# Reordered first-phase prologue: constants on their own semaphore, second token tile's layer norm brought forward, weight splits moved later

A Trainium2 kernel in raw Bass, reviewed for correctness before it was run.

## The reference

~~~python
import numpy as np
import jax
import jax.numpy as jnp
def _softmax(x, axis=-1):
    return jax.nn.softmax(x, axis=axis)
def _gelu(x):
    return jax.nn.gelu(x, approximate=True)
def _silu(x):
    return jax.nn.silu(x)
def _sigmoid(x):
    return jax.nn.sigmoid(x)
def _layernorm(x, axis=-1, eps=1e-05):
    m = jnp.mean(x, axis=axis, keepdims=True)
    v = jnp.var(x, axis=axis, keepdims=True)
    return (x - m) / jnp.sqrt(v + eps)
def _scatter_add(tgt, idx, src, axis=0):
    return tgt.at[idx].add(src)
def _segment_sum(src, seg, n):
    return jax.ops.segment_sum(src, seg, n)
kernel_name = 'mk_macaron_d1_jaxref_r2_b2fbbc'
def setup_inputs(seed: int=0):
    np.random.seed(seed)
    _w = jnp.asarray
    def _L0_attn_setup():
        import jax, jax.numpy as jnp
        import numpy as np
        B, S, D, H, DFF = (4, 1024, 512, 16, 2048)
        HD = D // H
        def rmsnorm(x, scale, eps=1e-06):
            var = jnp.mean(jnp.square(x), axis=-1, keepdims=True)
            return x * jax.lax.rsqrt(var + eps) * scale
        def gdn_attention(x, wq, bq, wk, bk, wv, bv, wbeta, bbeta, wo, bo):
            b, s, _ = x.shape
            q = (x @ wq + bq).reshape(b, s, H, HD)
            k = (x @ wk + bk).reshape(b, s, H, HD)
            v = (x @ wv + bv).reshape(b, s, H, HD)
            k = k / (jnp.linalg.norm(k, axis=-1, keepdims=True) + 1e-06)
            beta = jax.nn.sigmoid(x @ wbeta + bbeta)[..., None]
            q = jnp.transpose(q, (1, 0, 2, 3))
            k = jnp.transpose(k, (1, 0, 2, 3))
            v = jnp.transpose(v, (1, 0, 2, 3))
            beta = jnp.transpose(beta, (1, 0, 2, 3))
            def _step(Sm, inputs):
                q_t, k_t, v_t, beta_t = inputs
                Sk = jnp.einsum('bhde,bhe->bhd', Sm, k_t)
                delta = v_t - Sk
                Sm = Sm + beta_t[..., None] * jnp.einsum('bhd,bhe->bhde', delta, k_t)
                o_t = jnp.einsum('bhde,bhe->bhd', Sm, q_t)
                return (Sm, o_t)
            S0 = jnp.zeros((b, H, HD, HD), x.dtype)
            _, outputs = jax.lax.scan(_step, S0, (q, k, v, beta))
            outputs = jnp.transpose(outputs, (1, 0, 2, 3)).reshape(b, s, D)
            return outputs @ wo + bo
        key = jax.random.key(seed)
        ks = jax.random.split(key, 16)
        s = 1.0 / np.sqrt(D)
        inp = {'x': jax.random.normal(ks[0], (B, S, D), jnp.float32), 'wq': jax.random.normal(ks[1], (D, D), jnp.float32) * s, 'bq': jnp.zeros((D,), jnp.float32), 'wk': jax.random.normal(ks[2], (D, D), jnp.float32) * s, 'bk': jnp.zeros((D,), jnp.float32), 'wv': jax.random.normal(ks[3], (D, D), jnp.float32) * s, 'bv': jnp.zeros((D,), jnp.float32), 'wbeta': jax.random.normal(ks[4], (D, H), jnp.float32) * s, 'bbeta': jnp.zeros((H,), jnp.float32), 'wo': jax.random.normal(ks[5], (D, D), jnp.float32) * s, 'bo': jnp.zeros((D,), jnp.float32), 'w1': jax.random.normal(ks[6], (D, DFF), jnp.float32) * s, 'b1': jnp.zeros((DFF,), jnp.float32), 'w2': jax.random.normal(ks[7], (DFF, D), jnp.float32) * (1.0 / np.sqrt(DFF)), 'b2': jnp.zeros((D,), jnp.float32), 'ln1_scale': jnp.ones((D,), jnp.float32), 'ln2_scale': jnp.ones((D,), jnp.float32)}
        return inp
    _L0_attn_in = _L0_attn_setup()
    def _L0_ffn_setup():
        import jax, jax.numpy as jnp
        import numpy as np
        D_MODEL = 512
        M = 64
        INNER = 16
        key = jax.random.key(seed)
        ks = jax.random.split(key, 9)
        def init(k, shape, fan_in):
            bound = 1.0 / np.sqrt(fan_in)
            return jax.random.uniform(k, shape, jnp.float32, -bound, bound)
        x = jax.random.normal(ks[0], (16, 2048, D_MODEL), dtype=jnp.float32)
        Win = init(ks[1], (D_MODEL, M), D_MODEL)
        bin_ = init(ks[2], (M,), D_MODEL)
        W1 = init(ks[3], (M, INNER), 1)
        b1 = init(ks[4], (M, INNER), 1)
        W2 = init(ks[5], (M, INNER), INNER)
        b2 = init(ks[6], (M,), INNER)
        Wout = init(ks[7], (M, D_MODEL), M)
        bout = init(ks[8], (D_MODEL,), M)
        return {'x': x, 'Win': Win, 'bin_': bin_, 'W1': W1, 'b1': b1, 'W2': W2, 'b2': b2, 'Wout': Wout, 'bout': bout}
    _L0_ffn_in = _L0_ffn_setup()
    _d = {'L0_attn_x': _L0_attn_in['x'], 'L0_attn_wq': _L0_attn_in['wq'], 'L0_attn_bq': _L0_attn_in['bq'], 'L0_attn_wk': _L0_attn_in['wk'], 'L0_attn_bk': _L0_attn_in['bk'], 'L0_attn_wv': _L0_attn_in['wv'], 'L0_attn_bv': _L0_attn_in['bv'], 'L0_attn_wbeta': _L0_attn_in['wbeta'], 'L0_attn_bbeta': _L0_attn_in['bbeta'], 'L0_attn_wo': _L0_attn_in['wo'], 'L0_attn_bo': _L0_attn_in['bo'], 'L0_attn_w1': _L0_attn_in['w1'], 'L0_attn_b1': _L0_attn_in['b1'], 'L0_attn_w2': _L0_attn_in['w2'], 'L0_attn_b2': _L0_attn_in['b2'], 'L0_attn_ln1_scale': _L0_attn_in['ln1_scale'], 'L0_attn_ln2_scale': _L0_attn_in['ln2_scale'], 'L0_ffn_Win': _L0_ffn_in['Win'], 'L0_ffn_bin_': _L0_ffn_in['bin_'], 'L0_ffn_W1': _L0_ffn_in['W1'], 'L0_ffn_b1': _L0_ffn_in['b1'], 'L0_ffn_W2': _L0_ffn_in['W2'], 'L0_ffn_b2': _L0_ffn_in['b2'], 'L0_ffn_Wout': _L0_ffn_in['Wout'], 'L0_ffn_bout': _L0_ffn_in['bout']}
    _x0 = _d['L0_attn_x']
    _d['L0_attn_x'] = jax.random.normal(jax.random.fold_in(jax.random.key(seed), 1), (1, 8192, 512), dtype=_x0.dtype)
    del _x0
    return _d
def reference(L0_attn_x, L0_attn_wq, L0_attn_bq, L0_attn_wk, L0_attn_bk, L0_attn_wv, L0_attn_bv, L0_attn_wbeta, L0_attn_bbeta, L0_attn_wo, L0_attn_bo, L0_attn_w1, L0_attn_b1, L0_attn_w2, L0_attn_b2, L0_attn_ln1_scale, L0_attn_ln2_scale, L0_ffn_Win, L0_ffn_bin_, L0_ffn_W1, L0_ffn_b1, L0_ffn_W2, L0_ffn_b2, L0_ffn_Wout, L0_ffn_bout):
    def _L0_attn_ref(x, wq, bq, wk, bk, wv, bv, wbeta, bbeta, wo, bo, w1, b1, w2, b2, ln1_scale, ln2_scale):
        import jax, jax.numpy as jnp
        import numpy as np
        B, S, D, H, DFF = (4, 1024, 512, 16, 2048)
        HD = D // H
        def rmsnorm(x, scale, eps=1e-06):
            var = jnp.mean(jnp.square(x), axis=-1, keepdims=True)
            return x * jax.lax.rsqrt(var + eps) * scale
        def gdn_attention(x, wq, bq, wk, bk, wv, bv, wbeta, bbeta, wo, bo):
            b, s, _ = x.shape
            q = (x @ wq + bq).reshape(b, s, H, HD)
            k = (x @ wk + bk).reshape(b, s, H, HD)
            v = (x @ wv + bv).reshape(b, s, H, HD)
            k = k / (jnp.linalg.norm(k, axis=-1, keepdims=True) + 1e-06)
            beta = jax.nn.sigmoid(x @ wbeta + bbeta)[..., None]
            q = jnp.transpose(q, (1, 0, 2, 3))
            k = jnp.transpose(k, (1, 0, 2, 3))
            v = jnp.transpose(v, (1, 0, 2, 3))
            beta = jnp.transpose(beta, (1, 0, 2, 3))
            def _step(Sm, inputs):
                q_t, k_t, v_t, beta_t = inputs
                Sk = jnp.einsum('bhde,bhe->bhd', Sm, k_t)
                delta = v_t - Sk
                Sm = Sm + beta_t[..., None] * jnp.einsum('bhd,bhe->bhde', delta, k_t)
                o_t = jnp.einsum('bhde,bhe->bhd', Sm, q_t)
                return (Sm, o_t)
            S0 = jnp.zeros((b, H, HD, HD), x.dtype)
            _, outputs = jax.lax.scan(_step, S0, (q, k, v, beta))
            outputs = jnp.transpose(outputs, (1, 0, 2, 3)).reshape(b, s, D)
            return outputs @ wo + bo
        residual = x
        h = rmsnorm(x, ln1_scale)
        h = gdn_attention(h, wq, bq, wk, bk, wv, bv, wbeta, bbeta, wo, bo)
        x = h + residual
        residual = x
        h = rmsnorm(x, ln2_scale)
        h = jax.nn.gelu(h @ w1 + b1) @ w2 + b2
        return h + residual
    def _L0_ffn_ref(x, Win, bin_, W1, b1, W2, b2, Wout, bout):
        import jax, jax.numpy as jnp
        import numpy as np
        D_MODEL = 512
        M = 64
        INNER = 16
        s = jnp.einsum('btd,dm->btm', x, Win) + bin_
        h = jax.nn.relu(s[..., None] * W1 + b1)
        g = jnp.einsum('btmh,mh->btm', h, W2) + b2
        out = jnp.einsum('btm,md->btd', g, Wout) + bout
        return out
    x = L0_attn_x
    x = x + 0.5 * _L0_ffn_ref(_layernorm(x, axis=-1), L0_ffn_Win, L0_ffn_bin_, L0_ffn_W1, L0_ffn_b1, L0_ffn_W2, L0_ffn_b2, L0_ffn_Wout, L0_ffn_bout)
    x = x + _L0_attn_ref(_layernorm(x, axis=-1), L0_attn_wq, L0_attn_bq, L0_attn_wk, L0_attn_bk, L0_attn_wv, L0_attn_bv, L0_attn_wbeta, L0_attn_bbeta, L0_attn_wo, L0_attn_bo, L0_attn_w1, L0_attn_b1, L0_attn_w2, L0_attn_b2, L0_attn_ln1_scale, L0_attn_ln2_scale)
    x = x + 0.5 * _L0_ffn_ref(_layernorm(x, axis=-1), L0_ffn_Win, L0_ffn_bin_, L0_ffn_W1, L0_ffn_b1, L0_ffn_W2, L0_ffn_b2, L0_ffn_Wout, L0_ffn_bout)
    return x
_drawn_inputs = setup_inputs
def setup_inputs(seed=0):
    import zlib
    import numpy as np
    out = dict(_drawn_inputs(seed))
    spreads = {'L0_attn_bq': (0.0, 0.1),
     'L0_attn_bk': (0.0, 0.1),
     'L0_attn_bv': (0.0, 0.1),
     'L0_attn_bbeta': (0.0, 0.284),
     'L0_attn_bo': (0.0, 0.386),
     'L0_attn_b1': (0.0, 0.551),
     'L0_attn_b2': (0.0, 0.358),
     'L0_attn_ln1_scale': (1.0, 0.2),
     'L0_attn_ln2_scale': (1.0, 0.566)}
    factors = {'L0_ffn_bin_': 8.0}
    for name, (base, spread) in spreads.items():
        noise = np.random.default_rng([zlib.crc32(name.encode()), seed]).standard_normal(out[name].shape)
        drawn = base * np.exp(spread * noise) if base else spread * noise
        out[name] = jnp.asarray(drawn.astype(out[name].dtype))
    for name, factor in factors.items():
        out[name] = (out[name] * factor).astype(out[name].dtype)
    return out
~~~

## The kernel before

This version passed the check below.

Parts that the change does not touch are left out, as marked.

~~~python
from contextlib import ExitStack
import concourse.bass as bass
import concourse.mybir as mybir
import numpy as np
F32 = mybir.dt.float32
F32R = mybir.dt.float32r
ALU = mybir.AluOpType
ACT = mybir.ActivationFunctionType
AX = mybir.AxisListType
P = 128
D = 512
NF = D // P
HEADS, HD = 16, 32
GROUPS = HEADS // 4
DFF = 2048
NM = DFF // P
TOK = 512
NB = TOK // P
SUP = 1024
CH = 32
NC = SUP // CH
NU = GROUPS * NC
TC = TOK // CH
TU = GROUPS * TC
K2, V2, Q2, P2, B2 = range(5)
WIDE = 2 * CH
LN_EPS, RMS_EPS, NORM_EPS = 1e-5, 1e-6, 1e-6
SHORT = {"allow_slow_non_contiguous": True}
C_ID, C_GM, C_POW, C_END = 0, 128, 192, 204
# ... lines 30 to 40 left out
PROJ = [("b", 0)] + [(k, g4) for g4 in range(GROUPS) for k in ("v", "q", "k")]
PROJ_AT = {kg: j for j, kg in enumerate(PROJ)}
KINDS = ("v", "q", "k")
H_BANK, X_BANK, WIN_BANK = (3, 4, 5), (3, 4, 3, 4), 5
NG = 2 * GROUPS
# ... lines 46 to 64 left out
def macaron(nc, a, consts, out, x1_d, z_d, heads_d, lt_d, xt_d):
    T = a["L0_attn_x"].shape[1]
    NT, NS = T // TOK, T // SUP
    CHUNKS = NS * NC
    NBLK = T // P
# ... lines 70 to 74 left out
    def col(v):
        return v.rearrange("(p o) -> p o", o=1)
    def row(v, n):
        return v.rearrange("(o n) -> o n", o=1).broadcast_to([P, n])
    def flat(v):
# ... lines 80 to 86 left out
    with ExitStack() as top:
        def sems(names):
            return [top.enter_context(nc.semaphore(n)) for n in names.split()]
        def sbuf(stack, name, shape, dt=F32):
            return stack.enter_context(nc.sbuf_tensor(name, shape, dt))
        bank = [top.enter_context(nc.psum_tensor(f"bank{i}", [P, 512], F32)) for i in range(8)]
        cst = sbuf(top, "cst", [P, C_END])
        win = sbuf(top, "win", [P, NF, P])
        wout = sbuf(top, "wout", [P, D])
        w1t = sbuf(top, "w1t", [P, 8])
        b1t = sbuf(top, "b1t", [P, 8])
        w2t = sbuf(top, "w2t", [P, 8])
        bint = sbuf(top, "bint", [P, 1])
        b2t = sbuf(top, "b2t", [P, 1])
        boutb = sbuf(top, "boutb", [P, D])
        rs_x1 = sbuf(top, "rs_x1", [P, NBLK])
        nm_x1 = sbuf(top, "nm_x1", [P, NBLK])
        ident = cst[:, C_ID:C_GM]
        gmask = cst[:, C_GM:C_POW].rearrange("p (s i) -> p s i", s=2)
        neg_half, pos_half = cst[:, C_POW:C_POW + 4], cst[:, C_POW + 8:C_POW + 9]
        d_par, o_zb2, a_half, v_fold, done1, done2 = sems("d_par o_zb2 a_half v_fold done1 done2")
        PAR = 16 * 15
        d_x, d_x1, (p_win, p_wout) = sems("d_x0 d_x1"), sems("d_s0 d_s1"), sems("p_win p_wout")
        d_stage = sems(" ".join(f"d_stage{i}" for i in range(8)))
        STAGED2 = 32
        STAGED3 = [48] * 4 + [16] * 4
        with ExitStack() as st:
            kb2 = [sbuf(st, f"kb{i}", [P, TC, GROUPS, CH]) for i in range(2)]
            vb = sbuf(st, "vb", [P, TC, GROUPS, CH])
            qk = sbuf(st, "qk", [P, 2, TC, GROUPS, CH])
            pb = sbuf(st, "pb", [P, TC, GROUPS, CH])
            rawk = sbuf(st, "rawk", [P, TC, GROUPS, CH])
            kbuf = sbuf(st, "kbuf", [P, TC, GROUPS, CH])
            ltb = sbuf(st, "ltb", [P, TC, GROUPS, CH])
            sq = sbuf(st, "sq", [P, TC, CH])
            bs = sbuf(st, "bs", [P, TC, CH])
            bg1 = [sbuf(st, f"bg{i}", [P, TC, GROUPS]) for i in range(2)]
            nrm = sbuf(st, "nrm", [P, TU])
            stage1 = [every(b[:, 4 * n:4 * n + 4, :, :]) for b in (kbuf, ltb) for n in range(4)]
            wp = {n: (sbuf(st, f"w{n}_hi", [P, NF, D], F32R), sbuf(st, f"w{n}_lo", [P, NF, D], F32R))
# ... lines 127 to 132 left out
            X = [sbuf(st, f"X{i}", [P, NB, D]) for i in range(2)]
            Y = [sbuf(st, f"Y{i}", [P, NB, D]) for i in range(2)]
# ... lines 135 to 258 left out
        def pe_project(e):
            released = {}
            def bank_free(bk):
                if bk in released:
                    e.wait_ge(*released[bk])
            def turn_x(t, f):
                bk = X_BANK[f]
                e.wait_ge(a_y0, 4 * t + 4)
# ... lines 267 to 310 left out
                        m = product(e, bank[bk][:, :], (w[0][:, f, c], w[1][:, f, c]),
                                    (hT1[0][:, f, :], hT1[1][:, f, :]), f == 0, f == NF - 1)
                m.then_inc(p_proj, 1)
                released[bk] = a_ev, 13 * t + j + 1
            def gram(t, n):
                bk, g4 = 6 + n % 2, n // 2
                e.wait_ge(v_kbT, 4 * t + g4 + 1)
                e.wait_ge(v_KT, 4 * t + g4 + 1)
                e.wait_ge(a_ev, 13 * t + PROJ_AT["q", g4] + 1)
                bank_free(bk)
                for i in range(8):
                    for h in range(4):
                        r, c = slice(32 * h, 32 * h + 32), 8 * (n % 2) + i
                        m = e.matmul(bank[bk][r, i * WIDE:(i + 1) * WIDE].rearrange("p (s i) -> p s i", s=2),
                                     rawk[r, c, g4, :], qk[r, :, c, g4, :], start=i == 0, stop=True,
                                     skip_group_check=True)
                m.then_inc(p_gram, 1)
                released[bk] = v_P, NG * t + n + 1
            e.wait_ge(d_par, PAR)
            e.wait_ge(a_half, 2)
            for f in range(NF):
                turn_x(0, f)
            hidden(0)
            ffn_out(0)
            for f in range(NF):
                turn_h(0, f)
            for f in range(NF):
                turn_x(1, f)
            for t in range(NT):
                project(t, 0)
                project(t, 1)
                if t + 1 < NT:
                    hidden(t + 1)
                project(t, 2)
                project(t, 3)
                if t:
                    gram(t - 1, 4)
                    gram(t - 1, 5)
                project(t, 4)
                project(t, 5)
                project(t, 6)
                if t + 1 < NT:
                    ffn_out(t + 1)
                project(t, 7)
                if t:
                    gram(t - 1, 6)
# ... lines 357 to 359 left out
                if t + 2 < NT:
                    turn_x(t + 2, 0)
                    turn_x(t + 2, 1)
                gram(t, 0)
                gram(t, 1)
                project(t, 10)
                if t + 2 < NT:
                    turn_x(t + 2, 2)
                    turn_x(t + 2, 3)
                project(t, 11)
                if t + 1 < NT:
# ... lines 371 to 379 left out
        def act_project(e):
            def norm0(t, b):
                i = t % 2
                e.wait_ge(v_nm0, t + 1)
                if t >= 2 and b == 0:
                    e.wait_ge(p_ht, 4 * (t - 1))
                e.activation(Y[i][:, b, :], X[i][:, b, :], ACT.Identity, bias=nm1[:, b:b + 1],
                             scale=rs1[:, b:b + 1]).then_inc(a_y0, 1)
            def norm1(t, b):
                i = t % 2
                e.wait_ge(v_nm1, 2 * t + 1)
                if b == 0:
                    e.wait_ge(p_xt, 4 * t + 4)
                e.activation(Y[i][:, b, :], X[i][:, b, :], ACT.Identity, bias=sh1[:, b:b + 1],
                             scale=sc1[:, b:b + 1]).then_inc(a_y1, 1)
            def x_turned(t, f):
                e.wait_ge(p_xt, 4 * t + f + 1)
                if t and f == 0:
# ... lines 398 to 400 left out
                if f == 2 and t >= 2 and group_out(t - 2) is not None:
                    e.wait_ge(d_xt0, 16 * (group_out(t - 2) + 1))
                e.activation(xT1[:, f, :], bank[X_BANK[f]][:, :], ACT.Copy).then_inc(a_xT, 1)
            def h_turned(t, f):
                e.wait_ge(p_ht, 4 * t + f + 1)
# ... lines 406 to 410 left out
                e.activation(hT1[0][:, f, :], bank[h_bank(t, f)][:, :], ACT.Copy,
                             scale=ln1[:, f:f + 1]).then_inc(a_hi, 1)
            def relus(t, *hs):
                for h in hs:
                    if h == 0:
                        e.wait_ge(p_win, t + 1)
                        if t == 0:
                            e.wait_ge(v_fold, 1)
                    if 8 * t + h >= 2:
                        e.wait_ge(v_g, 8 * t + h - 1)
                    e.activation(relu1[h % 2][:, :], bank[WIN_BANK][:, :], ACT.Relu, bias=b1t[:, h:h + 1],
                                 scale=w1t[:, h:h + 1]).then_inc(a_relu, 1)
            def evict(t, j):
                kind, g4 = PROJ[j]
# ... lines 425 to 454 left out
            def proj_free(t, j):
                n = 13 * t + j
                m = n - 2
                while m >= 0 and PROJ[m % 13][0] not in ("b", "v"):
                    m -= 2
                if m >= 0 and PROJ[m % 13][0] == "b":
                    e.wait_ge(v_bs, m // 13 + 1)
                elif m >= 0:
                    e.wait_ge(v_V, 4 * (m // 13) + PROJ[m % 13][1] + 1)
            def square(t, g4):
                n = 4 * t + g4
                e.wait_ge(v_K, n + 1)
                if n:
                    e.wait_ge(v_nrm, n)
                e.activation(sq[:, :, :], kb2[t % 2][:, :, g4, :], ACT.Square).then_inc(a_sq, 1)
            def split(i):
                e.wait_ge(d_stage[i % 8], 16 * (i // 8 + 1))
                e.activation(pieces1[i][1], stage1[i % 8], ACT.Copy).then_inc(a_whi, 1)
            loads = [(cst[:, :], consts), (boutb[:, :], row(a["L0_ffn_bout"], D))]
            for h in range(2):
                r = slice(64 * h, 64 * h + 64)
                loads += [(win[:, :, r], a["L0_ffn_Win"].rearrange("(k p) m -> p k m", p=P)),
                          (wout[r, :], a["L0_ffn_Wout"]),
                          (w1t[r, :], W1[:, 8 * h:8 * h + 8]), (b1t[r, :], B1[:, 8 * h:8 * h + 8]),
                          (w2t[r, :], W2[:, 8 * h:8 * h + 8]), (bint[r, :], col(a["L0_ffn_bin_"]))]
            loads.append((b2t[0:64, :], col(a["L0_ffn_b2"])))
            e.wait_ge(o_zb2, 1)
            for o, s in loads:
                e.dma_start(o, s).then_inc(d_par, 16)
            e.wait_ge(d_par, PAR)
            e.activation(wout[:, :], wout[:, :], ACT.Copy, scale=0.5).then_inc(a_half, 1)
            e.activation(boutb[:, :], boutb[:, :], ACT.Copy, scale=0.5).then_inc(a_half, 1)
            for b in range(NB):
                norm0(0, b)
            for f in range(NF):
                x_turned(0, f)
            relus(0, 0, 1, 2, 3)
            e.wait_ge(v_wbc, 4)
            e.activation(wb[:, :, :], wbeta, ACT.Copy).then_inc(a_wb, 1)
            split(0)
            relus(0, 4, 5)
            split(1)
            relus(0, 6, 7)
            for i in range(2, 7):
                split(i)
            norm1(0, 0)
            norm1(0, 1)
            split(7)
            norm1(0, 2)
            norm1(0, 3)
            split(8)
            for f in range(NF):
                h_turned(0, f)
            split(9)
            split(10)
            norm0(1, 0)
            split(11)
            for b in range(1, NB):
                norm0(1, b)
            for f in range(NF):
                x_turned(1, f)
            for t in range(NT):
                nxt, nx2 = t + 1 < NT, t + 2 < NT
                evict(t, 0)
                if t:
                    square(t - 1, 3)
                evict(t, 1)
                gate(t)
                if nxt:
                    relus(t + 1, 0, 1)
                evict(t, 2)
                if nxt:
                    relus(t + 1, 2, 3)
                evict(t, 3)
                if nxt:
                    relus(t + 1, 4, 5)
                evict(t, 4)
                square(t, 0)
                if nxt:
                    relus(t + 1, 6, 7)
                evict(t, 5)
                if nx2:
                    norm0(t + 2, 0)
                    norm0(t + 2, 1)
                evict(t, 6)
                if nx2:
                    norm0(t + 2, 2)
                    norm0(t + 2, 3)
                square(t, 1)
                evict(t, 7)
# ... lines 545 to 566 left out
        def dve_project(e):
            def stats0(t, b):
                e.wait_ge(d_x[t % 2], 16 * (t // 2 + 1))
                e.bn_stats(stats1[0][:, b, :], X[t % 2][:, b, :]).then_inc(v_bn0, 1)
            def mean0(t):
                e.wait_ge(v_bn0, 4 * t + 4)
                if t:
# ... lines 574 to 576 left out
                m.then_inc(v_ag0, 1)
            def shift0(t):
                e.wait_ge(o_rs0, 2 * t + 2)
                e.scalar_tensor_tensor(nm1[:, :], mv1[0][:, :, 0], -1.0, rs1[:, :],
                                       ALU.mult, ALU.mult).then_inc(v_nm0, 1)
            def add_bout(t, b):
                i = t % 2
                e.wait_ge(a_y0, 4 * t + b + 1)
                if t == 0 and b == 0:
                    e.wait_ge(a_half, 2)
                e.tensor_tensor(X[i][:, b, :], X[i][:, b, :], boutb[:, :], ALU.add).then_inc(v_xb, 1)
            def sums(t, *hs):
                for h in hs:
                    e.wait_ge(a_relu, 8 * t + h + 1)
# ... lines 591 to 595 left out
                    else:
                        e.wait_ge(v_g, 8 * t + h)
                        e.scalar_tensor_tensor(g1[:, :], relu1[h % 2][:, :], w2t[:, h:h + 1], g1[:, :],
                                               ALU.mult, ALU.add).then_inc(v_g, 1)
            def add_ffn(t):
                for b in range(NB):
                    e.wait_ge(p_wout, 4 * t + b + 1)
                    e.wait_ge(v_xb, 4 * t + b + 1)
                    e.tensor_tensor(X[t % 2][:, b, :], bank[6 + b % 2][:, :], X[t % 2][:, b, :],
                                    ALU.add).then_inc(v_x1, 1)
            def stats_x1(t, b):
                e.wait_ge(v_x1, 4 * t + 4)
                e.bn_stats(stats1[1][:, b, :], X[t % 2][:, b, :]).then_inc(v_bn1, 1)
            def mean1(t):
                e.wait_ge(v_bn1, 4 * t + 4)
                if t:
# ... lines 612 to 614 left out
                m.then_inc(v_ag1, 1)
            def shift1(t):
                e.wait_ge(o_rs1, 4 * t + 2)
                e.scalar_tensor_tensor(sh1[:, :], mv1[1][:, :, 0], -1.0, sc1[:, :],
                                       ALU.mult, ALU.mult).then_inc(v_nm1, 1)
            def shift_x1(t):
                u = slice(NB * t, NB * t + NB)
                e.wait_ge(o_rs1, 4 * t + 4)
# ... lines 623 to 651 left out
            def scale_k(t, g4):
                u, n = slice(g4 * TC, (g4 + 1) * TC), 4 * t + g4
                K = kb2[t % 2][:, :, g4, :]
# ... lines 655 to 675 left out
                                ALU.mult).then_inc(v_lt, 1)
                e.tensor_tensor(pb[:, c, g4, :], gb[:, :, 0, :], gmask[:, 1:2, :].broadcast_to([P, 8, CH]),
                                ALU.mult).then_inc(v_P, 1)
            def system0(t):
                n = group_out(t)
                if n is not None:
                    e.wait_ge(o_sol0, SOLVES0 * (n + 1))
                    e.wait_ge(p_win, min(t + 2, NT))
                    e.transpose(xt0.rearrange("p c i -> p i c"), N0).then_inc(v_back0, 1)
                n = group_in(t)
                if n is not None:
                    e.wait_ge(d_lt0, 16 * (n + 1))
                    if n:
                        e.wait_ge(v_back0, n)
                    e.transpose(N0, lt0.rearrange("p c i -> p i c")).then_inc(v_turn0, 1)
            def split(i):
                e.wait_ge(a_whi, i + 1)
                e.tensor_tensor(pieces1[i][2], stage1[i % 8], pieces1[i][1], ALU.subtract).then_inc(v_wlo, 1)
            e.wait_ge(d_par, PAR)
            e.scalar_tensor_tensor(b1t[:, :], w1t[:, :], bint[:, 0:1], b1t[:, :],
                                   ALU.mult, ALU.add).then_inc(v_fold, 1)
            for b in range(NB):
                stats0(0, b)
            mean0(0)
            shift0(0)
            for b in range(NB):
                add_bout(0, b)
            sums(0, 0, 1, 2, 3)
            e.wait_ge(d_w1, SMALL1)
            for h in range(4):
                e.tensor_copy(wbeta[:, :, 32 * h:32 * h + GROUPS], wbraw[:, :, h:HEADS:4]).then_inc(v_wbc, 1)
            e.wait_ge(a_wb, 1)
            wb4, wbeta4 = (w.rearrange("p k (h c) -> p k h c", c=32) for w in (wb[:, :, :], wbeta))
            e.tensor_tensor(wb4[:, :, :, 16:16 + GROUPS], wbeta4[:, :, :, 0:GROUPS], wb4[:, :, :, 0:GROUPS],
                            ALU.subtract).then_inc(v_wb, 1)
            split(0)
            sums(0, 4, 5)
            split(1)
            sums(0, 6, 7)
            split(2)
            add_ffn(0)
            split(3)
            stats_x1(0, 0)
            stats_x1(0, 1)
            split(4)
            stats_x1(0, 2)
            stats_x1(0, 3)
            mean1(0)
            split(5)
            shift1(0)
            split(6)
            shift_x1(0)
            split(7)
            split(8)
            for f in range(NF):
                h_low(0, f)
            stats0(1, 0)
            stats0(1, 1)
            split(9)
            stats0(1, 2)
            stats0(1, 3)
            mean0(1)
            split(10)
            shift0(1)
            add_bout(1, 0)
            split(11)
            for b in range(1, NB):
                add_bout(1, b)
            for t in range(NT):
                nxt, nx2 = t + 1 < NT, t + 2 < NT
                if t:
                    mask(t - 1, 2)
                    mask(t - 1, 3)
                    turn_k(t - 1, 3)
                turn_beta(t)
                if t:
                    scale_k(t - 1, 2)
                turn_v(t, 0)
                if t:
                    norms(t - 1, 3)
                if nxt:
                    sums(t + 1, 0, 1)
                if t:
                    turn_kb(t - 1, 2)
                if nx2:
                    stats0(t + 2, 0)
                    stats0(t + 2, 1)
                if nxt:
                    sums(t + 1, 2, 3)
                if nx2:
                    stats0(t + 2, 2)
                    stats0(t + 2, 3)
                    mean0(t + 2)
                if t:
                    scale_k(t - 1, 3)
                turn_k(t, 0)
                if nxt:
                    sums(t + 1, 4, 5)
                if t:
                    mask(t - 1, 4)
# ... lines 776 to 808 left out
                if nxt:
                    shift_x1(t + 1)
                mask(t, 0)
                mask(t, 1)
# ... lines 813 to 815 left out
            mask(NT - 1, 2)
            mask(NT - 1, 3)
            turn_k(NT - 1, 3)
            scale_k(NT - 1, 2)
            norms(NT - 1, 3)
            turn_kb(NT - 1, 2)
            scale_k(NT - 1, 3)
            mask(NT - 1, 4)
            mask(NT - 1, 5)
            turn_kb(NT - 1, 3)
            mask(NT - 1, 6)
            mask(NT - 1, 7)
        def pool_project(e):
            def deviation0(t):
                e.wait_ge(v_ag0, t + 1)
                e.tensor_scalar(rs1[:, :], mv1[0][:, :, 1], LN_EPS, None, ALU.add).then_inc(o_rs0, 1)
                e.wait_ge(o_rs0, 2 * t + 1)
                if t == 0:
                    e.wait_ge(d_par, PAR)
                e.tensor_tensor(rs1[:, :], rs1[:, :], neg_half, ALU.pow).then_inc(o_rs0, 1)
            def deviation1(t):
                e.wait_ge(v_ag1, t + 1)
                if t:
                    e.wait_ge(a_y1, 4 * t)
                e.tensor_scalar(sc1[:, :], mv1[1][:, :, 1], 1.0 + RMS_EPS, RMS_EPS * LN_EPS,
                                ALU.mult, ALU.add).then_inc(o_rs1, 1)
                e.wait_ge(o_rs1, 4 * t + 1)
                e.tensor_tensor(sc1[:, :], sc1[:, :], neg_half, ALU.pow).then_inc(o_rs1, 1)
            def deviation_x1(t):
                u = slice(NB * t, NB * t + NB)
                e.tensor_scalar(rs_x1[:, u], mv1[1][:, :, 1], LN_EPS, None, ALU.add).then_inc(o_rs1, 1)
                e.wait_ge(o_rs1, 4 * t + 3)
                e.tensor_tensor(rs_x1[:, u], rs_x1[:, u], neg_half, ALU.pow).then_inc(o_rs1, 1)
            def root(t, g4):
                e.wait_ge(v_nrm, 4 * t + g4 + 1)
                u = slice(g4 * TC, (g4 + 1) * TC)
                e.tensor_tensor(nrm[:, u], nrm[:, u], pos_half.broadcast_to([P, TC]), ALU.pow).then_inc(o_pow, 1)
# ... lines 853 to 868 left out
                    e.memset(diagonal0, 1.0)
                if k:
                    e.wait_ge(o_sol0, base + k)
                if k % 2 == 0:
                    e.tensor_tensor(tt, N0[:, j + 1:CH, j:j + 1].broadcast_to([P, rows, j]),
                                    N0[:, j:j + 1, 0:j].broadcast_to([P, rows, j]), ALU.mult).then_inc(o_sol0, 1)
                else:
                    e.tensor_tensor(N0[:, j + 1:CH, 0:j], N0[:, j + 1:CH, 0:j], tt, ALU.add).then_inc(o_sol0, 1)
            def system0(t, place):
                for n in range(GROUPS):
                    at = 4 * (t - AT0 - EACH0 * n) + place - 2
                    if 0 <= at < 10:
                        for k in range(6 * at, 6 * at + 6):
                            solve0(n, k)
            e.memset(b2t[:, :], 0.0).then_inc(o_zb2, 1)
            e.memset(wbeta, 0.0).then_inc(o_z, 1)
            e.memset(bbeta[:, :], 0.0).then_inc(o_z, 1)
            deviation0(0)
            deviation1(0)
            deviation_x1(0)
            deviation0(1)
            for t in range(NT):
                if t:
                    beta_k(t - 1, 2)
                    root(t - 1, 3)
                system0(t, 0)
                if t + 2 < NT:
                    deviation0(t + 2)
                if t:
                    beta_k(t - 1, 3)
                system0(t, 1)
                root(t, 0)
                system0(t, 2)
                if t + 1 < NT:
                    deviation1(t + 1)
                beta_k(t, 0)
                root(t, 1)
                if t + 1 < NT:
                    deviation_x1(t + 1)
# ... lines 908 to 936 left out
        RK, RV, RX = range(3)
        RQ, RP, RB = range(3)
        sysb = sysf[:, :, 0:CH * CH].rearrange("p n (i j) -> p n i j", i=CH)
        diagonal = sysf[:, :, :].rearrange("p n (i x) -> p n i x", x=CH + 1)[:, :, :, 0]
        SLOTS = solver_slots(NS)
        SOLVES = 2 * (CH - 2)
        B_WO, B_R, B_DELTA, B_STATE, B_OUT = 0, (1, 3), (4, 5), 6, (7, 2)
# ... lines 944 to 958 left out
        def sp_delta(e):
# ... lines 960 to 1002 left out
            load_system(1)
            e.dma_start(bo[:, :], row(a["L0_attn_bo"], D)).then_inc(d_bo, 16)
            for c in range(4, 6):
                load_a(c)
# ... lines 1007 to 1038 left out
        def pe_delta(e):
# ... lines 1040 to 1068 left out
            def out_product(ks):
                for k in ks:
                    f, (x, y) = k // 3, ((0, 0), (0, 1), (1, 0))[k % 3]
                    m = e.matmul(bank[B_WO][:, :], oh[x][:, f, :], wo[y][:, f, :], start=k == 0, stop=k == 11)
                    if k == 11:
                        m.then_inc(p_wo, 1)
            e.wait_ge(done1, 5)
            e.wait_ge(o_s0, 3)
            e.matmul(bank[B_STATE][:, 0:P], heads(sT[0][:, :, :]), heads(sT[0][:, :, :]), start=True, stop=True)
# ... lines 1078 to 1147 left out
        def act_delta(e):
# ... lines 1149 to 1153 left out
            def delta(c):
                e.wait_ge(p_delta, c + 1)
                e.activation(heads(de[c % 2][:, :, :]), bank[B_DELTA[(c // 2) % 2]][:, c % 2 * P:(c % 2 + 1) * P],
                             ACT.Copy).then_inc(a_delta, 2)
            def state(c):
                e.wait_ge(p_state, c + 1)
                e.activation(heads(sT[(c + 1) % 4][:, :, :]), bank[B_STATE][:, 0:P], ACT.Copy).then_inc(a_state, 2)
            def high(q):
                e.wait_ge(p_o, 2 * q + 3)
                e.wait_ge(p_wo, q // 2 + 1)
                e.activation(pair_half(oh[0], q), pair_bank(q), ACT.Copy).then_inc(a_ohi, 1)
            def normalize(blk):
                i = blk % 2
# ... lines 1167 to 1169 left out
                e.activation(zb[i][:, :], x1b[i][:, :], ACT.Identity, bias=nm_x1[:, blk:blk + 1],
                             scale=rs_x1[:, blk:blk + 1]).then_inc(a_y2, 1)
            def split_wo(k):
                e.wait_ge(d_stage[k], STAGED2 + 16)
                e.activation(wo[0][:, k, :], stage2[k], ACT.Copy).then_inc(a_wohi, 1)
            e.wait_ge(done1, 5)
            e.wait_ge(o_s0, 3)
            keys(0)
            for c in range(CHUNKS):
# ... lines 1179 to 1191 left out
                if at == 1 and i is not None:
                    e.wait_ge(d_w1s[i % 2], 16 * (i // 2 + 1))
                    e.activation(pieces2[i][1], w1s[i % 2][:, :], ACT.Copy).then_inc(a_w1hi, 1)
            high(CHUNKS // 2 - 2)
            high(CHUNKS // 2 - 1)
            normalize(NBLK - 1)
        def dve_delta(e):
# ... lines 1199 to 1212 left out
            def solve(s, kind, j):
                rows, n = CH - 1 - j, SOLVES * s + 2 * (j - 1)
                N = sysb[:, 0:3, :, :]
# ... lines 1216 to 1237 left out
            def add_out(blk):
# ... lines 1239 to 1241 left out
                e.tensor_tensor(zb[i][:, :], bank[B_WO][:, :], zb[i][:, :], ALU.add).then_inc(v_z, 8)
            e.wait_ge(done1, 5)
            e.memset(oh[0][:, :, :].bitcast(F32), 0.0)
            e.memset(oh[1][:, :, :].bitcast(F32), 0.0).then_inc(v_olo, 8)
# ... lines 1246 to 1265 left out
        def pool_delta(e):
            def solve(s, kind, j):
                rows, n = CH - 1 - j, (SOLVES + 1) * s + 2 * j - 1
                N = sysb[:, 3, :, :]
# ... lines 1270 to 1285 left out
            def add_bo(blk):
# ... lines 1287 to 1290 left out
                e.tensor_tensor(zb[i][:, :], zb[i][:, :], bo[:, :], ALU.add).then_inc(o_yb, 1)
            e.wait_ge(done1, 5)
            e.memset(sT[3][:, :, :], 0.0).then_inc(o_s0, 1)
            e.memset(de[1][:, :, :], 0.0).then_inc(o_s0, 1)
# ... lines 1295 to 1302 left out
        with ExitStack() as st:
# ... lines 1304 to 1309 left out
            Z = [sbuf(st, f"Z{i}", [P, NB, D]) for i in range(2)]
            H = sbuf(st, "H", [P, NB, D])
# ... lines 1312 to 1332 left out
        def sp_dense(e):
# ... lines 1334 to 1349 left out
            e.dma_start(ln2[:, :], a["L0_attn_ln2_scale"].rearrange("(g p) -> p g", p=P), **SHORT).then_inc(d_w3, 16)
            e.dma_start(b2b[:, :], row(a["L0_attn_b2"], D)).then_inc(d_w3, 16)
            for i in range(NP3):
                if i >= 8:
# ... lines 1354 to 1364 left out
        def pe_dense(e):
# ... lines 1366 to 1369 left out
            def turn_h(t, f):
# ... lines 1371 to 1376 left out
                released[bk] = v_lo3, 4 * t + f + 1
            def turn_x(t, f):
                bk = 6 + f % 2
                e.wait_ge(a_y3, 4 * t + 4)
# ... lines 1381 to 1424 left out
            def ffn(t, m):
# ... lines 1426 to 1430 left out
                elif m in (8, 9):
                    ffn_out(t, 2 * (m - 8))
                    ffn_out(t, 2 * (m - 8) + 1)
            e.wait_ge(done2, 5)
            for f in range(NF):
                turn_h(0, f)
# ... lines 1437 to 1452 left out
        def act_dense(e):
# ... lines 1454 to 1462 left out
            def h_turned(t, f):
                e.wait_ge(p_ht3, 4 * t + f + 1)
                if f == 0:
                    if t:
                        e.wait_ge(p_up, NM * t)
                    else:
                        e.wait_ge(d_w3, SMALL3)
                e.activation(hT3[0][:, f, :], bank[6 + f % 2][:, :], ACT.Copy, scale=ln2[:, f:f + 1]).then_inc(a_hi3, 1)
            def gelu(t, m):
                n, k = NM * t + m, m % 2
# ... lines 1473 to 1477 left out
                if n >= 2:
                    e.wait_ge(p_down, n - 1)
                e.activation(gh[k][0][:, :], gl[k][:, :], ACT.Copy).then_inc(a_gh, 1)
            def normalize(t, b):
                if b == 0:
# ... lines 1483 to 1486 left out
                e.activation(H[:, b, :], Z[t % 2][:, b, :], ACT.Identity, bias=nm3[:, b:b + 1],
                             scale=rs3[:, b:b + 1]).then_inc(a_y3, 1)
            def x_turned(t, f):
                e.wait_ge(p_xt3, 4 * t + f + 1)
                if f == 0:
                    if t:
                        e.wait_ge(p_win, NT + t)
                    else:
                        e.wait_ge(v_wlo3, NP3)
                e.activation(xT3[:, f, :], bank[6 + f % 2][:, :], ACT.Copy).then_inc(a_xT3, 1)
            def relus(t, *hs):
                for h in hs:
                    if h == 0:
# ... lines 1500 to 1502 left out
                    e.activation(relu3[h % 2][:, :], bank[6][:, :], ACT.Relu, bias=b1t[:, h:h + 1],
                                 scale=w1t[:, h:h + 1]).then_inc(a_relu3, 1)
            def split(i):
                e.wait_ge(d_stage[i % 8], STAGED3[i % 8] + 16 * (i // 8 + 1))
                e.activation(pieces3[i][1], stage3[i % 8], ACT.Copy).then_inc(a_whi3, 1)
            def ffn(t, m):
                if m == 2:
# ... lines 1510 to 1519 left out
                elif m == 7:
                    relus(t, 4, 5, 6, 7)
            e.wait_ge(done2, 5)
            for b in range(NB):
                square(0, b)
# ... lines 1525 to 1546 left out
        def dve_dense(e):
# ... lines 1548 to 1579 left out
            def shift(t):
                e.wait_ge(o_rs3, 2 * t + 2)
                e.scalar_tensor_tensor(nm3[:, :], mv3[:, :, 0], -1.0, rs3[:, :], ALU.mult, ALU.mult).then_inc(v_nm3, 1)
            def sums(t, *hs):
                for h in hs:
                    e.wait_ge(a_relu3, 8 * t + h + 1)
# ... lines 1586 to 1590 left out
                    else:
                        e.wait_ge(v_g3, 8 * t + h)
                        e.scalar_tensor_tensor(g3[:, :], relu3[h % 2][:, :], w2t[:, h:h + 1], g3[:, :],
                                               ALU.mult, ALU.add).then_inc(v_g3, 1)
            def add_ffn(t, b):
                e.wait_ge(p_wout, 4 * (NT + t) + b + 1)
                e.wait_ge(o_xb3, 4 * t + b + 1)
# ... lines 1598 to 1601 left out
            def ffn(t, m):
# ... lines 1603 to 1615 left out
                elif m in (8, 9):
                    add_ffn(t, 2 * (m - 8))
                    add_ffn(t, 2 * (m - 8) + 1)
            e.wait_ge(done2, 5)
            mean_square(0)
            scale_h(0)
# ... lines 1622 to 1645 left out
        def pool_dense(e):
# ... lines 1647 to 1659 left out
            def deviation(t):
# ... lines 1661 to 1665 left out
                e.tensor_tensor(rs3[:, :], rs3[:, :], neg_half, ALU.pow).then_inc(o_rs3, 1)
            def add_bout(t, b):
                e.wait_ge(a_y3, 4 * t + b + 1)
                e.tensor_tensor(Z[t % 2][:, b, :], Z[t % 2][:, b, :], boutb[:, :], ALU.add).then_inc(o_xb3, 1)
            e.wait_ge(done2, 5)
            inverse_root(0)
            for t in range(NT):
# ... lines 1673 to 1685 left out
        def _(e):
            sp_project(e)
            e.wait_ge(done1, 4)
            e.wait_ge(d_xt0, 16 * GROUPS)
            for s in (d_k, d_v, d_q, d_b, d_p, d_lts):
                e.wait_ge(s, 16 * NT)
            for s in d_x1:
                e.wait_ge(s, 16 * (NT // 2))
            e.drain().then_inc(done1, 1)
            sp_delta(e)
            e.wait_ge(done2, 4)
            for s in d_z:
                e.wait_ge(s, 16 * (NBLK // 2))
            e.drain().then_inc(done2, 1)
            sp_dense(e)
        @block.scalar
        def _(e):
            act_project(e)
            e.drain().then_inc(done1, 1)
            act_delta(e)
            e.drain().then_inc(done2, 1)
            act_dense(e)
        @block.vector
        def _(e):
            dve_project(e)
            e.drain().then_inc(done1, 1)
            dve_delta(e)
            e.drain().then_inc(done2, 1)
            dve_dense(e)
        @block.gpsimd
        def _(e):
            pool_project(e)
            e.drain().then_inc(done1, 1)
            pool_delta(e)
            e.drain().then_inc(done2, 1)
            pool_dense(e)
        @block.tensor
        def _(e):
            pe_project(e)
            e.drain().then_inc(done1, 1)
            pe_delta(e)
            e.drain().then_inc(done2, 1)
            pe_dense(e)
_INS = ['L0_attn_x', 'L0_attn_wq', 'L0_attn_bq', 'L0_attn_wk', 'L0_attn_bk', 'L0_attn_wv', 'L0_attn_bv',
# ... lines 1730 to 1732 left out
def kernel(**inputs):
# ... lines 1734 to 1740 left out
    for name in _INS:
        v = _np.ascontiguousarray(inputs[name])
        arrays[f"in_{name}"] = v
        args[name] = nc.dram_tensor(f"in_{name}", v.shape, _mybir.dt.from_np(v.dtype), kind="ExternalInput").ap()
    arrays["consts"] = shape_constants()
    consts = nc.dram_tensor("consts", arrays["consts"].shape, f32, kind="ExternalInput").ap()
    shape = inputs['L0_attn_x'].shape
    T = shape[1]
    out = nc.dram_tensor("out", shape, f32, kind="ExternalOutput").ap()
    x1_d = nc.dram_tensor("x1_scratch", (T, D), f32).ap()
    z_d = nc.dram_tensor("z_scratch", (T, D), f32).ap()
    heads_d = nc.dram_tensor("heads_scratch", (T // CH, P, 5, GROUPS * CH), f32).ap()
    lt_d = nc.dram_tensor("lt_scratch", (T // SUP, P, NC, GROUPS, CH), f32).ap()
    xt_d = nc.dram_tensor("xt_scratch", (NC, P, GROUPS, CH), f32).ap()
# ... lines 1755 to 1758 left out
~~~

## The change

The change shortens the start-up of the first phase. The small constants table gets its own DMA semaphore, so the first transposes and the Pool power step no longer wait for all parameter loads. Token tile 1's statistics, normalisation and transposes move ahead of tile 0's FFN output. The hi/lo weight splits move behind the critical path, filling gaps that used to stall VectorE and ScalarE.

~~~diff
--- before.py
+++ after.py
@@ -103,10 +103,10 @@
         nm_x1 = sbuf(top, "nm_x1", [P, NBLK])
         ident = cst[:, C_ID:C_GM]
         gmask = cst[:, C_GM:C_POW].rearrange("p (s i) -> p s i", s=2)
         neg_half, pos_half = cst[:, C_POW:C_POW + 4], cst[:, C_POW + 8:C_POW + 9]
-        d_par, o_zb2, a_half, v_fold, done1, done2 = sems("d_par o_zb2 a_half v_fold done1 done2")
-        PAR = 16 * 15
+        d_cst, d_par, o_zb2, a_half, v_fold, done1, done2 = sems("d_cst d_par o_zb2 a_half v_fold done1 done2")
+        PAR = 16 * 14
         d_x, d_x1, (p_win, p_wout) = sems("d_x0 d_x1"), sems("d_s0 d_s1"), sems("p_win p_wout")
         d_stage = sems(" ".join(f"d_stage{i}" for i in range(8)))
         STAGED2 = 32
         STAGED3 = [48] * 4 + [16] * 4
@@ -325,18 +325,19 @@
                                      rawk[r, c, g4, :], qk[r, :, c, g4, :], start=i == 0, stop=True,
                                      skip_group_check=True)
                 m.then_inc(p_gram, 1)
                 released[bk] = v_P, NG * t + n + 1
-            e.wait_ge(d_par, PAR)
-            e.wait_ge(a_half, 2)
+            e.wait_ge(d_cst, 16)
             for f in range(NF):
                 turn_x(0, f)
+            e.wait_ge(d_par, PAR)
             hidden(0)
+            for f in range(NF):
+                turn_x(1, f)
+            e.wait_ge(a_half, 2)
             ffn_out(0)
             for f in range(NF):
                 turn_h(0, f)
-            for f in range(NF):
-                turn_x(1, f)
             for t in range(NT):
                 project(t, 0)
                 project(t, 1)
                 if t + 1 < NT:
@@ -469,51 +470,43 @@
                 e.activation(sq[:, :, :], kb2[t % 2][:, :, g4, :], ACT.Square).then_inc(a_sq, 1)
             def split(i):
                 e.wait_ge(d_stage[i % 8], 16 * (i // 8 + 1))
                 e.activation(pieces1[i][1], stage1[i % 8], ACT.Copy).then_inc(a_whi, 1)
-            loads = [(cst[:, :], consts), (boutb[:, :], row(a["L0_ffn_bout"], D))]
+            loads = [(boutb[:, :], row(a["L0_ffn_bout"], D))]
             for h in range(2):
                 r = slice(64 * h, 64 * h + 64)
                 loads += [(win[:, :, r], a["L0_ffn_Win"].rearrange("(k p) m -> p k m", p=P)),
                           (wout[r, :], a["L0_ffn_Wout"]),
                           (w1t[r, :], W1[:, 8 * h:8 * h + 8]), (b1t[r, :], B1[:, 8 * h:8 * h + 8]),
                           (w2t[r, :], W2[:, 8 * h:8 * h + 8]), (bint[r, :], col(a["L0_ffn_bin_"]))]
             loads.append((b2t[0:64, :], col(a["L0_ffn_b2"])))
+            e.dma_start(cst[:, :], consts).then_inc(d_cst, 16)
             e.wait_ge(o_zb2, 1)
             for o, s in loads:
                 e.dma_start(o, s).then_inc(d_par, 16)
-            e.wait_ge(d_par, PAR)
-            e.activation(wout[:, :], wout[:, :], ACT.Copy, scale=0.5).then_inc(a_half, 1)
-            e.activation(boutb[:, :], boutb[:, :], ACT.Copy, scale=0.5).then_inc(a_half, 1)
             for b in range(NB):
                 norm0(0, b)
+            e.wait_ge(d_par, PAR)
+            e.activation(boutb[:, :], boutb[:, :], ACT.Copy, scale=0.5).then_inc(a_half, 1)
             for f in range(NF):
                 x_turned(0, f)
-            relus(0, 0, 1, 2, 3)
+            e.activation(wout[:, :], wout[:, :], ACT.Copy, scale=0.5).then_inc(a_half, 1)
+            for b in range(NB):
+                norm0(1, b)
+            relus(0, 0, 1, 2, 3, 4, 5, 6, 7)
+            for f in range(NF):
+                x_turned(1, f)
             e.wait_ge(v_wbc, 4)
             e.activation(wb[:, :, :], wbeta, ACT.Copy).then_inc(a_wb, 1)
-            split(0)
-            relus(0, 4, 5)
-            split(1)
-            relus(0, 6, 7)
-            for i in range(2, 7):
+            for i in range(6):
                 split(i)
-            norm1(0, 0)
-            norm1(0, 1)
-            split(7)
-            norm1(0, 2)
-            norm1(0, 3)
-            split(8)
+            for b in range(NB):
+                norm1(0, b)
+            split(6)
             for f in range(NF):
                 h_turned(0, f)
-            split(9)
-            split(10)
-            norm0(1, 0)
-            split(11)
-            for b in range(1, NB):
-                norm0(1, b)
-            for f in range(NF):
-                x_turned(1, f)
+            for i in range(7, 12):
+                split(i)
             for t in range(NT):
                 nxt, nx2 = t + 1 < NT, t + 2 < NT
                 evict(t, 0)
                 if t:
@@ -690,58 +683,50 @@
                     e.transpose(N0, lt0.rearrange("p c i -> p i c")).then_inc(v_turn0, 1)
             def split(i):
                 e.wait_ge(a_whi, i + 1)
                 e.tensor_tensor(pieces1[i][2], stage1[i % 8], pieces1[i][1], ALU.subtract).then_inc(v_wlo, 1)
+            for b in range(NB):
+                stats0(0, b)
+            mean0(0)
+            stats0(1, 0)
+            stats0(1, 1)
+            shift0(0)
+            stats0(1, 2)
+            stats0(1, 3)
             e.wait_ge(d_par, PAR)
             e.scalar_tensor_tensor(b1t[:, :], w1t[:, :], bint[:, 0:1], b1t[:, :],
                                    ALU.mult, ALU.add).then_inc(v_fold, 1)
-            for b in range(NB):
-                stats0(0, b)
-            mean0(0)
-            shift0(0)
-            for b in range(NB):
-                add_bout(0, b)
-            sums(0, 0, 1, 2, 3)
+            mean0(1)
+            add_bout(0, 0)
+            add_bout(0, 1)
+            shift0(1)
+            add_bout(0, 2)
+            add_bout(0, 3)
             e.wait_ge(d_w1, SMALL1)
             for h in range(4):
                 e.tensor_copy(wbeta[:, :, 32 * h:32 * h + GROUPS], wbraw[:, :, h:HEADS:4]).then_inc(v_wbc, 1)
+            sums(0, 0, 1, 2, 3, 4, 5, 6, 7)
+            for b in range(NB):
+                add_bout(1, b)
+            add_ffn(0)
+            for b in range(NB):
+                stats_x1(0, b)
+            mean1(0)
             e.wait_ge(a_wb, 1)
             wb4, wbeta4 = (w.rearrange("p k (h c) -> p k h c", c=32) for w in (wb[:, :, :], wbeta))
             e.tensor_tensor(wb4[:, :, :, 16:16 + GROUPS], wbeta4[:, :, :, 0:GROUPS], wb4[:, :, :, 0:GROUPS],
                             ALU.subtract).then_inc(v_wb, 1)
             split(0)
-            sums(0, 4, 5)
-            split(1)
-            sums(0, 6, 7)
-            split(2)
-            add_ffn(0)
-            split(3)
-            stats_x1(0, 0)
-            stats_x1(0, 1)
+            shift1(0)
+            for i in range(1, 4):
+                split(i)
+            shift_x1(0)
             split(4)
-            stats_x1(0, 2)
-            stats_x1(0, 3)
-            mean1(0)
             split(5)
-            shift1(0)
-            split(6)
-            shift_x1(0)
-            split(7)
-            split(8)
             for f in range(NF):
                 h_low(0, f)
-            stats0(1, 0)
-            stats0(1, 1)
-            split(9)
-            stats0(1, 2)
-            stats0(1, 3)
-            mean0(1)
-            split(10)
-            shift0(1)
-            add_bout(1, 0)
-            split(11)
-            for b in range(1, NB):
-                add_bout(1, b)
+            for i in range(6, 12):
+                split(i)
             for t in range(NT):
                 nxt, nx2 = t + 1 < NT, t + 2 < NT
                 if t:
                     mask(t - 1, 2)
@@ -830,9 +815,9 @@
                 e.wait_ge(v_ag0, t + 1)
                 e.tensor_scalar(rs1[:, :], mv1[0][:, :, 1], LN_EPS, None, ALU.add).then_inc(o_rs0, 1)
                 e.wait_ge(o_rs0, 2 * t + 1)
                 if t == 0:
-                    e.wait_ge(d_par, PAR)
+                    e.wait_ge(d_cst, 16)
                 e.tensor_tensor(rs1[:, :], rs1[:, :], neg_half, ALU.pow).then_inc(o_rs0, 1)
             def deviation1(t):
                 e.wait_ge(v_ag1, t + 1)
                 if t:
@@ -883,11 +868,11 @@
             e.memset(b2t[:, :], 0.0).then_inc(o_zb2, 1)
             e.memset(wbeta, 0.0).then_inc(o_z, 1)
             e.memset(bbeta[:, :], 0.0).then_inc(o_z, 1)
             deviation0(0)
+            deviation0(1)
             deviation1(0)
             deviation_x1(0)
-            deviation0(1)
             for t in range(NT):
                 if t:
                     beta_k(t - 1, 2)
                     root(t - 1, 3)
~~~

## The check

The check is the build for the chip, then a run in the instruction-level simulator with its race detector on. The run must end, and the outputs must be finite and agree with the reference within bounds. The ways it can end:

A. it passes
B. a data race: two accesses to the same memory (SBUF, PSUM or DRAM) that nothing orders, a PSUM bank conflict among them
C. a semaphore race: a wait that different increments can meet, or an increment or clear that is not ordered with a wait and can change what the wait sees
D. deadlock or hang: instructions wait on each other for ever, whether the build finds the cycle, the simulator stops, or the run times out
E. NaN or inf turns up in an output or on the way
F. wrong values: finite, but they differ from the reference by more than the check allows
G. a read of memory that was never written or still holds another tile's data, or an access out of bounds
H. the build refuses the kernel: no space, an operand or instruction that the hardware rules do not allow, or a check of the builder such as low-precision accumulation
I. the chip stops the program with an error

## The review, before the run

**Load counts.** `loads` now holds 1 + 2·6 + 1 = 14 entries, matching `PAR = 16 * 14`; `cst` alone raises `d_cst` to 16. PE waits for `d_cst` before using `ident`, and for `d_par` before `hidden(0)` reads `win`. Pool waits for `d_cst` before `neg_half`. VectorE's later `gmask` reads follow through `o_rs0`. Safe.

**a_half.** It is raised once for `boutb` and, after `x_turned(0, f)`, once for `wout`. Both consumers, `add_bout(0, 0)` and PE before `ffn_out(0)`, wait for 2. `x_turned(0)` needs only `turn_x(0)`, hence `d_cst` and four `norm0(0, b)`. No cycle.

**Deadlock walk.**
- `norm0(1)` needs `v_nm0` 2, from `shift0(1)`, which needs `o_rs0` 4. `deviation0(1)` now precedes `deviation1(0)` on Pool, so this resolves.
- ScalarE's eight `relus` and VectorE's eight `sums` advance together.
- PE's `turn_x(1, 2)` needs `a_xT` 5, from `x_turned(1, 0)` after the relus. Of PE's work those need only `hidden(0)`, already issued.
- `split(0)` on ScalarE precedes `norm1(0)`, so VectorE reaches `shift1(0)`.
- `split(8..11)` need stages freed by VectorE splits 0 to 3, all before `h_low`.
- One dependence is hidden: SP must issue the X[1] load before any stage reload that waits on a split, since `stats0(1, 0)` now precedes every split.

**PSUM.** `released` follows PE issue order. `turn_x(1)` reuses banks 3 and 4 under `a_xT`; `turn_h(0)` comes after it and ScalarE serves them in that order. Bank 5 is held until the relus. The output banks 6 and 7 are unaffected. Safe.

**xT1 and Y.** `x_turned(1)` overwrites `xT1` after the relus waited for `p_win` 1. `norm0(1)` writes `Y[1]`, apart from `Y[0]`. `wbeta` now stays live across `norm0(1)`; it is a view whose backing buffer is not shown.

**Single-buffered layer-norm state: least trusted.** `stats1[0]`, `mv1[0]`, `rs1` and `nm1` have one copy for all tiles.

- `rs1`: `norm0(0, b)` on ScalarE reads `scale=rs1[:, b:b + 1]`. `deviation0(1)` on Pool overwrites it after only `e.wait_ge(v_ag0, t + 1)`. Previously `mean0(1)` followed all `add_bout(0, b)`, whose `e.wait_ge(a_y0, 4 * t + b + 1)` proved that `norm0(0)` had finished. Now `mean0(1)` precedes `add_bout(0, 0)`. Between `shift0(0)` and `mean0(1)`, VectorE waits only for `d_x[1]`, `d_par` and its own statistics. None of these orders ScalarE's reads.
- `nm1`: `shift0(1)` comes after `add_bout(0, 0)`, whose wait for `a_half` 2 proves all four `norm0(0, b)` complete, since ScalarE raises `a_half` on later activations. It rewrites all four columns only after those reads of `bias=nm1[:, b:b + 1]`.
- For `rs1` the one rescue is the hidden line under `if t:` in `mean0`. If it waits for `a_y0` 4t, this hazard closes. `deviation1` carries its own `a_y1` wait, which suggests that the mean functions' hidden wait guards `mv1` through `v_nm0` or `v_nm1`. That would leave `rs1` open.
- `stats1[0]`: `stats0(1, 0)` and `stats0(1, 1)` directly follow `mean0(0)`, which reads the same columns. No wait for `v_ag0` lies between; before, `shift0(0)` stood there and waited for `o_rs0`. Both are VectorE instructions. The kernel elsewhere guards same-engine write-after-read: `if n: e.wait_ge(v_back0, n)` before refilling `N0`. The checker may therefore demand it here too.

**Numerics.** The arithmetic is unchanged. If ScalarE did read tile 1's `rs1`, values would be finite but wrong; a race detector would report the missing order first.

Chances: A 27%, B 61%, C 1%, D 6%, E 1%, F 2%, G 1%, H 1%, I 0%.

Forecast: B

## The result

The version failed with a data race.

~~~text
RaceCondition: Single-core race (core 0)
WRITE(stats0) without proper synchronization with prior op READ(stats0) which is DVE instruction #5, but this WRITE is only synchronized with DVE instructions through #4.
Prior Instruction I-8450 : DVE BNStatsAggregate wait:S[v_bn0]>=4 out=[dt.float32@mv0_set:[[8, 128], [1, 2]]] in=[dt.float32@stats0_set:[[24, 128], [1, 6]]] 
Current Instruction I-8455 : DVE BNStats wait:S[d_x1]>=16 out=[dt.float32@stats0_set:[[24, 128], [1, 6]]] in=[dt.float32@X1_set:[[2048, 128], [1, 512]]]  update:S[v_bn0]++1
~~~

## The repair

A later version passed the same check. Against the failing version:

~~~diff
--- before.py
+++ after.py
@@ -554,18 +554,20 @@
                 evict(t, 11)
                 if nxt:
                     for f in range(NF):
                         h_turned(t + 1, f)
                 evict(t, 12)
             square(NT - 1, 3)
         def dve_project(e):
             def stats0(t, b):
                 e.wait_ge(d_x[t % 2], 16 * (t // 2 + 1))
+                if t == 1 and b == 0:
+                    e.wait_ge(v_ag0, 1)
                 e.bn_stats(stats1[0][:, b, :], X[t % 2][:, b, :]).then_inc(v_bn0, 1)
             def mean0(t):
                 e.wait_ge(v_bn0, 4 * t + 4)
                 if t:
                     e.wait_ge(a_y0, 4 * t)
                 for b in range(NB):
                     m = e.bn_aggr(mv1[0][:, b, :], stats1[0][:, b, :])
                 m.then_inc(v_ag0, 1)
             def shift0(t):
~~~

## Why

**The fault.** `stats1[0]` is one buffer for all token tiles. VectorE fills it in `stats0` and reads it in `mean0`. The change placed the refill for tile 1 straight behind the read for tile 0:

`mean0(0)`
`stats0(1, 0)`
`stats0(1, 1)`
`shift0(0)`

The only wait in `stats0(1, 0)` is `e.wait_ge(d_x[t % 2], 16 * (t // 2 + 1))`, which is 16 on the load semaphore of X[1]. It says nothing about VectorE's own earlier reads.

**How the message comes about.** VectorE's first engine instructions are now the four `bn_stats` of `stats0(0, b)`, numbers 1 to 4. `mean0(0)` then waits `e.wait_ge(v_bn0, 4 * t + 4)`, which is 4. That wait proves numbers 1 to 4 complete, hence "only synchronized with DVE instructions through #4". Number 5 is the first `bn_aggr`, with b = 0. It is the prior READ in the message, and its printed wait is `S[v_bn0]>=4`.

The current instruction waits for `S[d_x1]>=16` and reads `X1_set`, so it belongs to tile 1. Its conflict with number 5, which reads column 0, makes it `stats0(1, 0)`. No wait since number 4 covers number 5.

**Why the earlier version was clean.** There `shift0(0)` stood directly after `mean0(0)` and waited `e.wait_ge(o_rs0, 2 * t + 2)`. Pool raises `o_rs0` only after `e.wait_ge(v_ag0, t + 1)`, and the last `bn_aggr` raises `v_ag0`. The round trip through Pool therefore ordered the reads before `stats0(1, 0)`, which came much later. Moving the statistics above `shift0(0)` removed that indirect order. `stats0(1, 1)` stood equally exposed. `stats0(1, 2)` and `stats0(1, 3)` still followed `shift0(0)`. The run stopped at the first report and shows nothing about the others.

**The repair.** Two lines in `stats0` remove it:

`if t == 1 and b == 0:`
`e.wait_ge(v_ag0, 1)`

`v_ag0` reaches 1 when the last of tile 0's four `bn_aggr` completes. VectorE waits once, before the first refill, and the other three columns follow it in program order. This is a real order on completion, so it cures the fault and does not merely silence the check. It cannot deadlock, because VectorE has already issued the `bn_aggr` that raises the semaphore.

The condition on `t == 1` was enough for the check. `stats0(2, 0)` comes after `shift0(1)`, which waits for `o_rs0` 4 and so for `v_ag0` 2. The order inside the main loop was not changed.

**What is unrelated.** The new `d_cst` semaphore, `PAR = 16 * 14`, the moved weight splits, the PE reorder and the Pool reorder all stayed, and the repaired version passed with them. The `rs1` and `nm1` overwrites are also cleared. The repair's context shows `e.wait_ge(a_y0, 4 * t)` under `if t:` in `mean0`. So `mean0(1)` waits until all four `norm0(0, b)` have completed, before `v_ag0` can reach 2.

**Not settled.** No run shows how far the refill and the read could actually overlap in time.

## On a chip

Harm on a chip is not shown, and the spacing makes it look unlikely: three other VectorE instructions stand between the read of either exposed column and its rewrite. The Trainium skill's VectorE perf-modes page reports stale same-engine read-after-write without a semaphore, cleared in that measurement by one intervening VectorE op, but it gives no measurement for a write after a read. Whether only the checker objects is therefore open.

## The review in hindsight

The forecast was B, and the review named the reported pair. It wrote that `stats0(1, 0)` and `stats0(1, 1)` "directly follow `mean0(0)`, which reads the same columns", and that `shift0(0)` with its wait on `o_rs0` used to stand between. It also cited `if n: e.wait_ge(v_back0, n)` as the kernel's own precedent for guarding a same-engine write after read. That is the step that matches the report.

Its order of suspicion was off. It put `rs1` first and gave the true fault last, with "may therefore demand it here too". The `rs1` hazard hung on the line under `if t:` in `mean0`, which was left out. The review said so, then guessed that the hidden wait guards `mv1` by way of `v_nm0` or `v_nm1`. The line turned out to be the rescue it had described, a wait for `a_y0` 4t.

The `stats1[0]` pair did not hang on that hidden wait. The `bn_aggr` line that reads `stats1[0]` was also left out, but the printed waits on `v_bn0` and the increment of `v_ag0` around it imply the read. The wait in `stats0` was printed in full, and `mean0` shows a VectorE wait on `v_bn0`, a semaphore raised by VectorE itself. That is a second sign that this kernel orders VectorE against VectorE by semaphore.

## What to carry to other kernels

When instructions on one engine are reordered, list every single-copy buffer they share and find the wait that orders each rewrite after the last read, even when both sit on the same engine. The race detector here did not accept VectorE program order alone for this write after a read. An instruction moved out from between two others may have carried that order indirectly, as `shift0(0)` did through another engine's semaphore. Here a wait on the last reader's completion semaphore before the refill restored it.
